# A change to a kernel

A Trainium2 kernel in raw Bass. Each change is traced through the code before it is run; then its result is given, and at the end why.

## The kernel

This version passes the check below. Parts that the changes do not touch are left out, as marked.

~~~python
from contextlib import ExitStack
import concourse.bass as bass
from concourse import mybir
F32 = mybir.dt.float32
I32 = mybir.dt.int32
U32 = mybir.dt.uint32
ALU = mybir.AluOpType
ACT = mybir.ActivationFunctionType
AX = mybir.AxisListType.X
P = 128
MUL = 64
HEADS = 8
# ... lines 13 to 15 left out
G = 16
# ... lines 17 to 20 left out
class Signal:
    def __init__(self, sem, unit=1, lead=0):
        self.sem, self.unit, self.lead = sem, unit, lead
    def credit(self, eng):
        eng.sem_inc(self.sem, self.lead * self.unit)
    def of(self, n):
        return (n + (self.lead + 1)) * self.unit
def wait(eng, signal, n):
    eng.wait_ge(signal.sem, signal.of(n))
class Kernel:
    pass
def program(nc, t, out):
    N, D = t["x"].shape
    E = t["src"].shape[0]
    NT = (N + P - 1) // P
    LAST = N - (NT - 1) * P
    NPAD = NT * P
    NB = (E + P * G - 1) // (P * G)
    ELAST = (E - (NB - 1) * P * G) // G
    assert NT == NB and NT % 2 == 1 and ELAST * G == E - (NB - 1) * P * G
    with ExitStack() as ctx:
# ... lines 42 to 44 left out
        k.N, k.D, k.E, k.NT, k.LAST, k.NPAD, k.NB, k.ELAST = N, D, E, NT, LAST, NPAD, NB, ELAST
        k.NEXP = t["L0_ffn_gate_w"].shape[1]
        k.FF = t["L0_ffn_w1"].shape[2]
        k.CAP = max(1, -(-5 * N // (4 * k.NEXP)))
        k.acc = ctx.enter_context(nc.sbuf_tensor("acc", [P, NT, D], F32))
        k.ident = ctx.enter_context(nc.sbuf_tensor("ident", [P, P], F32))
        k.ones = ctx.enter_context(nc.sbuf_tensor("ones", [P, P], F32))
        k.stats = ctx.enter_context(nc.sbuf_tensor("stats", [P, NT, 6], F32))
        k.weight = ctx.enter_context(nc.sbuf_tensor("weight", [P, NT], F32))
        k.back = ctx.enter_context(nc.sbuf_tensor("back", [P, NT], F32))
        k.ytab = dram(k, "ytab", [NPAD, D], F32)
        k.sctab = dram(k, "sctab", [NPAD, D], F32)
        k.xtab = dram(k, "xtab", [NT, P, D], F32)
        k.qtab = dram(k, "qtab", [NT, P, D], F32)
        k.tables = [dram(k, f"table{j}", [N + P, CNT + 1], F32) for j in range(TABLES)]
        k.srcp = dram(k, "srcp", [NB, P, G], I32)
        k.dstp = dram(k, "dstp", [NB, P, G], I32)
        k.shp = dram(k, "shp", [NB, P, G * 4], F32)
        k.attrp = dram(k, "attrp", [NB, P, G * 8], F32)
        k.buf = dram(k, "buf", [k.NEXP * k.CAP + NPAD, D], F32)
        k.ybuf = dram(k, "ybuf", [k.NEXP * k.CAP, D], F32)
# ... lines 66 to 71 stand in the diff
        stage_gnn(k)
        stage_route(k)
        stage_experts(k)
        stage_combine(k)
def new_sem(k, c, name):
    k.used.append(c.enter_context(k.nc.semaphore(name)))
    return k.used[-1]
def clear_semaphores(k):
    with k.nc.Block() as block:
        @block.gpsimd
        def _(pool):
            for s in k.used:
                pool.sem_clear(s)
    k.used = []
def dram(k, name, shape, dt):
    return k.nc.dram_tensor(name, shape, dt).ap()
def permuted_rows(w):
    for d in range(3):
        yield (d + 1) // 2, MUL * ((d + 1) % 2), w[MUL + d::3]
# ... lines 91 to 96 stand in the diff
    nc.vector.tensor_tensor(tmp[:, :], tmp[:, :], var[:, :], ALU.mult).then_inc(done, 1)
    dve.wait_ge(done, n + 2)
    nc.vector.scalar_tensor_tensor(out=rstd[:, :], in0=tmp[:, :], scalar=1.5, in1=rstd[:, :], op0=ALU.add, op1=ALU.mult).then_inc(done, 1)
    dve.wait_ge(done, n + 3)
def constants(k):
    nc = k.nc
    with ExitStack() as c:
        zeroed = new_sem(k, c, "c_zeroed")
        with nc.Block() as block:
            @block.gpsimd
            def _(pool):
                nc.gpsimd.memset(k.ident[:, :], 0.0)
                nc.gpsimd.memset(k.ones[:, :], 1.0).then_inc(zeroed, 1)
                pool.wait_ge(zeroed, 1)
                nc.gpsimd.affine_select(out=k.ident[:, :], in_=k.ident[:, :], compare_op=ALU.not_equal, fill=1.0,
                                        base=0, pattern=[[-1, P]], channel_multiplier=1)
def stage_nodes(k):
    nc, t, NT, D, N, LAST, NPAD = k.nc, k.t, k.NT, k.D, k.N, k.LAST, k.NPAD
# ... lines 115 to 117 left out
    FILL = 1024
    with ExitStack() as c:
        def sb(name, shape, dt=F32):
            return c.enter_context(nc.sbuf_tensor("n_" + name, shape, dt))
        def bank(name):
            return c.enter_context(nc.psum_tensor("n_" + name, [P, 512], F32))
        def sem(name):
            return new_sem(k, c, "n_" + name)
        stats, mv, mean = sb("stats", [P, NT, 6]), sb("mv", [P, NT, 4]), sb("mean", [P, NT])
        rstd, shift, grow = sb("rstd", [P, NT]), sb("shift", [P, NT]), sb("grow", [P, NT])
        vare, root = sb("vare", [P, NT]), sb("root", [P, NT])
        xp, xt = sb("xp", [P, 2, D]), sb("xt", [P, 2, 2, P])
        wq, wk, wv = sb("wq", [P, 2, D]), sb("wk", [P, 2, D]), sb("wv", [P, 2, D])
        wg = sb("wg", [P, 2, 2, P])
        low, exps = sb("low", [P, 2, D]), sb("exps", [P, 2, D])
        qlow, qexps, qf = sb("qlow", [P, 2, D]), sb("qexps", [P, 2, D]), sb("qf", [P, 2, D])
        kf, vf = sb("kf", [P, 2, D]), sb("vf", [P, 2, 2, P + 1])
        ysc = sb("ysc", [P, 2, 2, D])
        mask = sb("mask", [P, P])
        zer = sb("zer", [P, FILL])
        padsrc, padzero = sb("padsrc", [P, G], I32), sb("padzero", [P, G], I32)
        pT = [bank("pT0"), bank("pT1")]
# ... lines 140 to 146 stand in the diff
        xT_done = Signal(sem("xT_done"), lead=LEAD)
        xt_ready = Signal(sem("xt_ready"), lead=LEAD)
        prod_k = Signal(sem("prod_k"), lead=LEAD)
        prod_v = Signal(sem("prod_v"), lead=LEAD)
        prod_q = Signal(sem("prod_q"), lead=LEAD)
        prod_y = Signal(sem("prod_y"), lead=LEAD)
        k_low, k_exp, k_feat = (Signal(sem(s), lead=LEAD) for s in ("k_low", "k_exp", "k_feat"))
        q_low, q_exp, q_feat = (Signal(sem(s), lead=LEAD) for s in ("q_low", "q_exp", "q_feat"))
        v_copied = Signal(sem("v_copied"), lead=LEAD)
        y_copied = Signal(sem("y_copied"), lead=LEAD)
        grown = Signal(sem("grown"), lead=LEAD)
        kv_added = Signal(sem("kv_added"), lead=LEAD)
        xt_stored = [Signal(sem(f"xt_stored{j}"), 16, lead=1) for j in range(2)]
        stored = [Signal(sem(f"stored{j}"), 48, lead=1) for j in range(2)]
        masked, ln_ready = sem("masked"), sem("ln_ready")
        def tiles(eng, tile):
            tile(0, 0, 0, 2)
            tile(1, 1, 0, 2)
            with eng.Fori(0, (NT - 5) // 2) as i:
# ... lines 166 to 172 left out
        whole = (NB - 1) * P * G
        for name, to, w in (("src", k.srcp, 1), ("dst", k.dstp, 1), ("edge_attr_4", k.shp, 4), ("edge_attr_8", k.attrp, 8)):
# ... lines 175 to 178 left out
            edges.append((to[0:NB - 1].rearrange("b p f -> (b p) f"), flat.rearrange(pat, p=P, g=G)))
            pat = "(p g) -> p g" if w == 1 else "(p g) f -> p (g f)"
            edges.append((to[NB - 1, 0:ELAST, :], rest.rearrange(pat, g=G)))
        fills = []
        for tab in k.tables:
            flat = tab.rearrange("r c -> (r c)")
            total = ZR * (CNT + 1)
            chunk = P * FILL
            at = 0
            while at < total:
                n = min(chunk, total - at)
                w = n // P
                fills.append((flat[at:at + w * P].rearrange("(p w) -> p w", p=P), zer[:, 0:w]))
                at += w * P
                if n - w * P:
                    r = n - w * P
                    fills.append((flat[at:at + r].rearrange("(p w) -> p w", p=1), zer[0:1, 0:r]))
                    at += r
        LAID = len(edges) + len(fills) + 4
        with nc.Block() as block:
            @block.sync
            def _(sp):
                for i in range(NT // XT):
                    a, b = i * XT, min((i + 1) * XT, NT - 1)
# ... lines 203 to 208 stand in the diff
                                 xt[:, j, :, :].rearrange("p a b -> p (a b)")).then_inc(xt_stored[j].sem, 16)
                    wait(sp, q_feat, n)
                    sp.dma_start(k.qtab[bass.ds(n, 1), :, :].rearrange("a p d -> p (a d)"), qf[:, j, :]).then_inc(stored[j].sem, 16)
                    wait(sp, y_copied, n)
                    rows = bass.ds(n * P, P)
                    sp.dma_start(k.ytab[rows, :], ysc[:, j, 0, :]).then_inc(stored[j].sem, 16)
                    sp.dma_start(k.sctab[rows, :], ysc[:, j, 1, :]).then_inc(stored[j].sem, 16)
                for x in stored + xt_stored:
                    x.credit(sp)
                tiles(sp, tile)
                for x in (stored, xt_stored):
# ... lines 220 to 230 stand in the diff
                pool.wait_ge(memsets, 2)
                for x in x_in[:-1]:
                    pool.wait_ge(x, 16)
                for to, of in edges:
                    pool.dma_start(to, of).then_inc(laid, 16)
                for i, (to, of) in enumerate(fills):
                    wait(pool, prod_k, i * (NT - 8) // len(fills))
                    pool.dma_start(to, of).then_inc(laid, 16)
                tail = P - ELAST
                pool.dma_start(k.srcp[NB - 1, ELAST:P, :], padsrc[ELAST:P, :]).then_inc(laid, 16)
                pool.dma_start(k.dstp[NB - 1, ELAST:P, :], padzero[ELAST:P, :]).then_inc(laid, 16)
                pool.dma_start(k.shp[NB - 1, ELAST:P, :], zer[ELAST:P, 0:G * 4]).then_inc(laid, 16)
                pool.dma_start(k.attrp[NB - 1, ELAST:P, :], zer[ELAST:P, 0:G * 8]).then_inc(laid, 16)
# ... lines 244 to 308 left out
            def _(act):
                for s in (xp_ready, k_exp, q_exp, v_copied, y_copied):
                    s.credit(act)
                for w, to in ((t["L0_mix_Wq"], wq), (t["L0_mix_Wk"], wk), (t["L0_mix_Wv"], wv)):
                    for chunk, p0, rows in permuted_rows(w):
                        act.dma_start(to[p0:p0 + MUL, chunk, :], rows).then_inc(w_in, 16)
                act.wait_ge(memsets, 1)
                for m, (s, v) in enumerate(((t["L0_gnn_w1_s"], t["L0_gnn_w1_v"]), (t["L0_gnn_wsc_s"], t["L0_gnn_wsc_v"]))):
                    for chunk in range(2):
                        for h in range(2):
                            w = s if (chunk, h) == (0, 0) else v
                            act.dma_start(wg[h * MUL:(h + 1) * MUL, chunk, m, h * MUL:(h + 1) * MUL], w).then_inc(w1_in, 16)
# ... lines 321 to 351 left out
            def _(pe):
# ... lines 353 to 355 left out
                pe.wait_ge(w_in, 16 * 12)
                pe.wait_ge(w1_in, 16 * 8)
# ... lines 358 to 365 left out
                def add_kv(n, j, rows):
                    wait(pe, k_feat, n)
                    wait(pe, v_copied, n)
                    for ch in range(2):
                        m = nc.tensor.matmul(pKV[:, ch * (P + 1):(ch + 1) * (P + 1)], kf[0:rows, j, ch * P:(ch + 1) * P],
                                             vf[0:rows, j, ch, :], start=False, stop=True, skip_group_check=True)
# ... lines 372 to 400 left out
def stage_edges(k):
    nc, t, NB, N, D = k.nc, k.t, k.NB, k.N, k.D
    DUOS = G // 2
    TILES = NB * G
    AHEAD = 2
    BUFS = 4
    with ExitStack() as c:
        def sb(name, shape, dt=F32):
            return c.enter_context(nc.sbuf_tensor("e_" + name, shape, dt))
        def bank(name):
            return c.enter_context(nc.psum_tensor("e_" + name, [P, 512], F32))
        def sem(name):
            return new_sem(k, c, "e_" + name)
        srcI, dstI = sb("srcI", [P, 2, G], I32), sb("dstI", [P, 2, G], I32)
        sh, attr = sb("sh", [P, 2, G, 4]), sb("attr", [P, 2, G * 8])
        srcf, eq = sb("srcf", [P, 2, G]), sb("eq", [P, 2, G, P])
        cnt, rows = sb("cnt", [P, 2, G]), sb("rows", [P, 2, G], I32)
        flag, away = sb("flag", [P, G]), sb("away", [P, G])
# ... lines 419 to 426 stand in the diff
        wbd = sb("wbd", [P, BUFS, 2, P])
        te, ev = sb("te", [P, 2, 2, MUL]), sb("ev", [P, 2, 2, 3, MUL])
        ev2 = sb("ev2", [P, 2, 2, MUL])
        ev3 = sb("ev3", [P, 2, 2, MUL])
        msg = sb("msg", [P, BUFS, 2, 4, 2, MUL])
# ... lines 432 to 438 stand in the diff
        attr_turned, attrT_ready = Signal(sem("attr_turned")), Signal(sem("attrT_ready"))
        up = Signal(sem("up"))
        up_silu = Signal(sem("up_silu"), lead=LEAD)
        src_rows = Signal(sem("src_rows"))
        equal = Signal(sem("equal"), lead=LEAD)
        counted, flagged, rows_ready = Signal(sem("counted"), lead=LEAD), Signal(sem("flagged")), Signal(sem("rows_ready"))
        block_done = Signal(sem("block_done"), lead=LEAD)
        w_done = Signal(sem("w_done"), lead=LEAD)
        wac_ready = Signal(sem("wac_ready"), lead=LEAD)
        y_in = [Signal(sem(f"y_in{s}"), 16) for s in range(YSLOTS)]
        ev_ready, te_ready, ev2_ready, ev3_ready = (Signal(sem(s), lead=LEAD) for s in ("ev_ready", "te_ready", "ev2_ready", "ev3_ready"))
        msg_ready = Signal(sem("msg_ready"), lead=LEAD)
        summed = Signal(sem("summed"), lead=LEAD)
        total_ready = Signal(sem("total_ready"), lead=LEAD)
        added = [Signal(sem(f"added{j}"), 16, lead=2) for j in range(TABLES)]
# ... lines 454 to 457 left out
        def over_blocks(eng, body):
            body(0, 0, 0, 0, True)
            with eng.Fori(0, (NB - 3) // 2) as i:
                for j in range(2):
                    body(i * 2 + (j + 1), (j + 1) % 2, i + j, i + 1, False)
            body(NB - 2, 1, (NB - 3) // 2, (NB - 1) // 2, False)
            body(NB - 1, 0, (NB - 1) // 2, None, False)
        def duo_before(b, j, d):
            return (b, j, d - 1) if d else (b - 1, 1 - j, DUOS - 1)
        def duo_ahead(b, j, d):
            return (b, j, d + AHEAD) if d + AHEAD < DUOS else (b + 1, 1 - j, d + AHEAD - DUOS)
        def duo_of(b, d):
            return b * DUOS + d
        with nc.Block() as block:
# ... lines 472 to 486 stand in the diff
                    sp.wait_ge(block_done.sem, block_done.of(b - 2))
                    for to, of in ((srcI, k.srcp), (dstI, k.dstp), (attr, k.attrp)):
                        sp.dma_start(to[:, j, :], of[bass.ds(b, 1)].rearrange("a p f -> p (a f)")).then_inc(loaded[j], 16)
                    sp.dma_start(sh[:, j].rearrange("p g f -> p (g f)"),
                                 k.shp[bass.ds(b, 1)].rearrange("a p f -> p (a f)")).then_inc(loaded[j], 16)
                    mix.load(sp, b, j)
                with sp.Fori(0, NB // 2) as i:
                    for j in range(2):
                        load(i * 2 + j, j)
                        sp.dma_start(flat[:, bass.ds(i * (2 * ZW) + j * ZW, ZW)], zeros[:, :]).then_inc(zeros_in, 16)
                load(NB - 1, 0)
                sp.dma_start(flat[:, (NB - 1) * ZW:], zeros[:, 0:flat.shape[1] - (NB - 1) * ZW]).then_inc(zeros_in, 16)
                sp.wait_ge(zeros_in, 16 * NB)
            @block.gpsimd
# ... lines 501 to 508 stand in the diff
                pool.wait_ge(consts, 2)
                nc.gpsimd.affine_select(out=later[:, :], in_=later[:, :], compare_op=ALU.is_ge, fill=1024.0,
                                        base=0, pattern=[[-1, P]], channel_multiplier=1).then_inc(consts, 1)
                for j in range(TABLES):
                    for h in range(2):
                        rows_ = slice(N + h * P // 2, N + (h + 1) * P // 2)
                        pool.dma_start(k.tables[j][rows_, 0:MUL], zspare[:, :]).then_inc(added[j].sem, 16)
                def gather(j, g):
                    pool.indirect_dma_start(y[:, g % YSLOTS, :], None, k.ytab,
                                            bass.IndirectOffsetOnAxis(ap=dstI[:, j, g:g + 1], axis=0)).then_inc(y_in[g % YSLOTS].sem, 16)
                def scatter(b, j, d):
                    for u in range(2):
                        g = 2 * d + u
                        tab = g % TABLES
                        before = b * (G // TABLES) + (g // TABLES - 1)
                        pool.wait_ge(added[tab].sem, added[tab].of(before))
                        wait(pool, total_ready, b * G + g)
                        pool.sem_inc(paced, 1)
                        pool.indirect_dma_start(k.tables[tab], bass.IndirectOffsetOnAxis(ap=rows[:, j, g:g + 1], axis=0),
                                                total[:, g % OSLOTS, :], None, compute_op=ALU.add).then_inc(added[tab].sem, 16)
                def body(b, j, own, turn, first):
                    for d in range(DUOS):
                        wait(pool, msg_ready, duo_of(b, d))
                        pool.sem_inc(paced, 1)
                        for u in range(2):
                            g = 2 * d + u + YSLOTS
                            if g < G:
                                gather(j, g)
                            elif turn is not None:
                                if g == G:
                                    pool.wait_ge(loaded[1 - j], turn * 64 + 64)
                                    pool.sem_inc(paced, 1)
                                gather(1 - j, g - G)
# ... lines 542 to 547 left out
                scatter(NB - 1, 0, DUOS - 1)
# ... lines 549 to 552 left out
            def _(act):
                for s in (wac_ready, total_ready, up_silu):
                    s.credit(act)
                mix.credit_act(act)
                def silu(to, of, scale, n):
                    wait(act, up, n)
                    nc.scalar.activation(to, of, ACT.Silu, scale=scale).then_inc(up_silu.sem, 1)
# ... lines 560 to 577 left out
                def totals(b, j, d):
                    if d == 0:
                        wait(act, rows_ready, b)
                    for u in range(2):
                        g = 2 * d + u
                        n = b * G + g
                        slot = g % OSLOTS
                        a = added[g % TABLES]
                        if not (isinstance(b, int) and b == 0 and g < OSLOTS):
                            act.wait_ge(a.sem, a.of(b * (G // TABLES) + (g // TABLES - OSLOTS // TABLES)))
# ... lines 588 to 590 left out
                def body(b, j, own, turn, first):
                    for d in range(DUOS):
                        if turn is not None or d + AHEAD < DUOS:
                            scaled(*duo_ahead(b, j, d))
                        mix.act(act, b, j, d, first)
                        if turn is not None and 1 <= d < 6:
                            prep(b + 1, 1 - j, d - 1)
                        if not (first and d == 0):
                            totals(*duo_before(b, j, d))
                act.wait_ge(fc_ready, 1)
                for s in range(5):
                    prep(0, 0, s)
                for d in range(AHEAD):
                    scaled(0, 0, d)
                over_blocks(act, body)
                totals(NB - 1, 0, DUOS - 1)
                for d in range(DUOS):
                    mix.act(act, NB, 1, d, last=True)
            @block.vector
# ... lines 610 to 616 stand in the diff
                    for to, of, by in ((0, 0, 0.125), (1, 2, 0.125), (2, 1, 0.125), (3, 3, 0.125 * 3 ** -0.5)):
                        m = nc.vector.tensor_scalar(fc3[s, h, to * MUL:(to + 1) * MUL], fc3r[s, of * MUL:(of + 1) * MUL], by, None, ALU.mult)
                nc.vector.tensor_copy(spare[:, :], spare_i[:, :]).then_inc(fc_ready, 1)
                dve.wait_ge(fc_ready, 1)
                def prep(b, j, step, turn):
                    if step == 0:
                        dve.wait_ge(loaded[j], turn * 64 + 64)
                        nc.vector.tensor_copy(srcf[:, j, :], srcI[:, j, :]).then_inc(src_float.sem, 1)
                    elif step in (3, 4, 5, 6):
                        q = step - 3
                        n = b * 4 + q
                        wait(dve, src_rows, n)
                        g = slice(4 * q, 4 * q + 4)
                        nc.vector.tensor_tensor(eq[:, j, g, :], pA[:, :].rearrange("p (g i) -> p g i", g=4),
# ... lines 631 to 638 left out
                    elif step == 7:
                        wait(dve, counted, b * 4 + 3)
                        nc.vector.tensor_scalar(flag[:, :], cnt[:, j, :], 1000.0, None, ALU.is_ge)
                        nc.vector.tensor_tensor(away[:, :], spare[:, :].to_broadcast([P, G]), srcf[:, j, :], ALU.subtract).then_inc(flagged.sem, 1)
# ... lines 643 to 645 left out
                        nc.vector.tensor_tensor(rows[:, j, :], srcf[:, j, :], away[:, :], ALU.add).then_inc(rows_ready.sem, 1)
                def messages(b, j, d):
                    n, par = duo_of(b, d), d % 2
                    s0 = (2 * d) % YSLOTS
                    for u in range(2):
                        dve.wait_ge(y_in[s0 + u].sem, y_in[s0 + u].of(b * (G // YSLOTS) + (2 * d) // YSLOTS))
# ... lines 652 to 672 left out
                mix.credit_dve(dve)
                for s in range(8):
                    prep(0, 0, s, 0)
                def body(b, j, own, turn, first):
                    for d in range(DUOS):
# ... lines 678 to 681 left out
                        mix.dve(dve, b, j, d, first)
                    wait(dve, msg_ready, duo_of(b, DUOS - 1))
                    dve.sem_inc(block_done.sem, 1)
                over_blocks(dve, body)
                for d in range(DUOS):
                    mix.dve(dve, NB, 1, d, last=True)
            @block.tensor
            def _(pe):
                for s in (w_done, summed):
                    s.credit(pe)
                mix.credit_pe(pe)
                pe.wait_ge(fc_ready, 1)
                def prep(b, j, step, turn):
# ... lines 695 to 698 left out
                    elif step in (1, 2):
# ... lines 700 to 703 left out
                        for q in range(4):
                            m = nc.tensor.matmul(pH[:, q * P:(q + 1) * P], fc1[:, 4 * h + q, :], attrT[:, :], start=True, stop=True)
                        m.then_inc(up.sem, 1)
                    elif step in (3, 4):
                        h = step - 3
                        wait(pe, up_silu, b * 4 + h + 1)
                        nc.tensor.matmul(pH[:, :], fc2[:, :], h1[:, h * 512:(h + 1) * 512], start=True, stop=True).then_inc(up.sem, 1)
# ... lines 711 to 721 left out
                def weights(b, j, d):
# ... lines 723 to 726 left out
                    for u in range(2):
                        m = nc.tensor.matmul(pW[d % 2][:, u * D:(u + 1) * D], h2[:, j, d * P:(d + 1) * P], fc3[:, u, :], start=True, stop=True)
                    m.then_inc(w_done.sem, 1)
                def sums(b, j, d):
                    n = duo_of(b, d)
                    wait(pe, msg_ready, n)
                    for u in range(2):
                        tile = b * G + 2 * d + u
# ... lines 735 to 737 left out
                def body(b, j, own, turn, first):
                    for d in range(DUOS):
                        if turn is not None or d + AHEAD < DUOS:
# ... lines 741 to 745 left out
                        mix.pe(pe, b, j, d, own, first)
                for s in range(8):
                    prep(0, 0, s, 0)
                for d in range(AHEAD):
                    weights(0, 0, d)
                over_blocks(pe, body)
                sums(NB - 1, 0, DUOS - 1)
                for d in range(2):
                    mix.pe(pe, NB, 1, d, 0, last=True)
        clear_semaphores(k)
class Mix:
    def __init__(self, k, c):
        self.k, nc, t, D = k, k.nc, k.t, k.D
        def sb(name, shape, dt=F32):
# ... lines 760 to 768 stand in the diff
        self.ve, self.sd, self.rs, self.nb = sb("ve", [P, 2]), sb("sd", [P, 2]), sb("rs", [P, 2]), sb("nb", [P, 2])
        self.mlp = sb("mlp", [P, D])
# ... lines 771 to 777 stand in the diff
        self.den_eps, self.den_inv, self.msg_T = s("den_eps"), s("den_inv"), s("msg_T")
        self.projected, self.stat, self.aggr, self.var_eps = s("projected"), s("stat"), s("aggr"), s("var_eps")
        self.sqrt, self.rstd, self.shift = s("sqrt"), s("rstd"), s("shift")
        self.normed, self.turned, self.turned_ready = s("normed"), s("turned"), s("turned_ready")
        self.hidden, self.hid_ready, self.mlp_out = s("hidden", LEAD), s("hid_ready", LEAD), s("mlp_out")
        self.mlp_kept = s("mlp_kept", LEAD)
# ... lines 784 to 807 stand in the diff
        sp.wait_ge(self.hidden.sem, self.hidden.of(n * 2 - 3))
        sp.dma_start(self.x[:, j, :, :].rearrange("p a b -> p (a b)"),
                     self.k.xtab[bass.ds(n, 1)].rearrange("a p d -> p (a d)")).then_inc(self.x_in[j], 16)
# ... lines 811 to 817 stand in the diff
        nc, k, D = self.k.nc, self.k, self.k.D
        def hidden(n, j, half):
            for m_ in (2 * half, 2 * half + 1):
                for ch in range(4):
                    x = self.x[:, j, ch, :] if ch < 2 else self.mT[:, ch - 2, :]
                    m = nc.tensor.matmul(self.bank(j)[:, m_ * P:(m_ + 1) * P], self.w1[:, ch, m_ * P:(m_ + 1) * P], x,
                                         start=ch == 0, stop=ch == 3)
            m.then_inc(self.hidden.sem, 1)
        if d == 0:
            if not first:
                wait(pe, self.hid_ready, (n - 1) * 2)
                hidden(n - 1, 1 - j, 1)
                wait(pe, self.turned_ready, n - 1)
            if not last:
                wait(pe, self.q_in, n)
# ... lines 833 to 837 left out
        elif d == 1 and not first:
            wait(pe, self.hid_ready, (n - 1) * 2 + 1)
            for ch in range(4):
                m = nc.tensor.matmul(self.bank(1 - j)[:, 0:D], self.hid[:, ch, :], self.w2[:, ch, :], start=ch == 0, stop=ch == 3)
            m.then_inc(self.mlp_out.sem, 1)
        elif d == 2 and not last:
            wait(pe, self.msg_T, n)
            for ch in range(2):
                m = nc.tensor.matmul(self.bank(j)[:, 0:D], self.msgT[:, ch, :], self.wm[:, ch, :], start=ch == 0, stop=ch == 1)
            m.then_inc(self.projected.sem, 1)
        elif d == 6:
            wait(pe, self.normed, n)
            pe.wait_ge(self.mlp_kept.sem, self.mlp_kept.of(n - 1))
            for ch in range(2):
                m = nc.tensor.transpose(self.bank(1 - j)[:, ch * P:(ch + 1) * P], self.mn[:, ch * P:(ch + 1) * P], k.ident[:, :])
            m.then_inc(self.turned.sem, 1)
        elif d == 7:
            wait(pe, self.turned_ready, n)
            pe.wait_ge(self.x_in[j], x_turn * 16 + 16)
# ... lines 857 to 863 stand in the diff
        if d == 1 and not last:
            pM = self.bank(j)
            wait(dve, self.attended, n)
            dve.wait_ge(self.acc_done.sem, self.acc_done.of(n - 2))
            nc.vector.tensor_scalar_add(self.den[:, :], pM[:, 0:D], ATT_EPS).then_inc(self.den_eps.sem, 1)
            wait(dve, self.den_eps, n)
            nc.vector.reciprocal(self.rden[:, :], self.den[:, :]).then_inc(self.den_inv.sem, 1)
            wait(dve, self.den_inv, n)
            nc.vector.tensor_tensor(self.msgT[:, :, :].rearrange("p a b -> p (a b)"), pM[:, D:2 * D], self.rden[:, :], ALU.mult).then_inc(self.msg_T.sem, 1)
        elif d == 3:
            if not last:
                wait(dve, self.projected, n)
                m = nc.vector.bn_stats(self.st[:, 0, :], self.bank(j)[:, 0:D])
# ... lines 877 to 893 left out
        elif d == 7 and not first:
            a = k.acc[:, bass.ds(n - 1, 1), :].rearrange("p a d -> p (a d)")
            wait(dve, self.out_normed, n - 1)
            nc.vector.tensor_tensor(a, a, self.b2[:, :], ALU.add).then_inc(self.gained.sem, 1)
            nc.vector.tensor_tensor(self.o2[:, :], self.o1[:, :], self.g2[:, :], ALU.mult).then_inc(self.acc_msg.sem, 1)
# ... lines 899 to 904 left out
    def act(self, act, n, j, d, first=False, last=False):
        nc, D = self.k.nc, self.k.D
        which = slice(1 if last else 0, 1 if first else 2)
# ... lines 908 to 927 left out
        elif d == 7 and not last:
            wait(act, self.turned, n)
            for ch in range(2):
                m = nc.scalar.activation(self.mT[:, ch, :], self.bank(1 - j)[:, ch * P:(ch + 1) * P], ACT.Identity,
                                         scale=self.g1[:, ch:ch + 1], bias=self.b1[:, ch:ch + 1])
            m.then_inc(self.turned_ready.sem, 1)
def stage_gnn(k):
    nc, t, NT, D, N = k.nc, k.t, k.NT, k.D, k.N
# ... lines 936 to 938 left out
    with ExitStack() as c:
        def sb(name, shape, dt=F32):
            return c.enter_context(nc.sbuf_tensor("g_" + name, shape, dt))
        def bank(name):
            return c.enter_context(nc.psum_tensor("g_" + name, [P, 512], F32))
        def sem(name):
            return new_sem(k, c, "g_" + name)
# ... lines 946 to 948 left out
        w2r, w2 = sb("w2r", [P, 2, MUL]), sb("w2", [P, 2, MUL])
# ... lines 950 to 954 left out
        w_in, loaded, ready = sem("w_in"), [sem("loaded0"), sem("loaded1")], sem("ready")
        sc_in = [sem("sc_in0"), sem("sc_in1")]
        s = lambda name: Signal(sem(name), lead=T + 1)
        summed, turned, turned_ready, through, with_sc = (s(x) for x in (
            "summed", "turned", "turned_ready", "through", "with_sc"))
        s = lambda name: Signal(sem(name), lead=LEAD)
        counted, degree, rooted, dn_ready, squares, eps_in, rms_ready, inv_ready, gained, added, stats_done = (s(x) for x in (
            "counted", "degree", "rooted", "dn_ready", "squares", "eps_in", "rms_ready", "inv_ready", "gained", "added", "stats_done"))
        def groups(eng, body):
            with eng.Fori(0, NG // 2) as i:
# ... lines 965 to 967 left out
        with nc.Block() as block:
            @block.sync
            def _(sp):
# ... lines 971 to 977 left out
                for to, of in ((0, "L0_gnn_w2_s"), (1, "L0_gnn_w2_v")):
                    sp.dma_start(w2r[:, to, :], t[of]).then_inc(w_in, 16)
                sp.dma_start(gain[:, 0:MUL], t["L0_gnn_g_s"].partition_broadcast(P)).then_inc(w_in, 16)
                sp.dma_start(gv[:, :], t["L0_gnn_g_v"].partition_broadcast(P)).then_inc(w_in, 16)
# ... lines 982 to 1009 left out
            def _(dve):
                for x in (counted, degree, dn_ready, with_sc, squares, eps_in, inv_ready, gained):
                    x.credit(dve)
                dve.wait_ge(w_in, 64)
                nc.vector.tensor_scalar(w2[:, :, :], w2r[:, :, :], (2.0 * MUL) ** -0.5, None, ALU.mult)
# ... lines 1015 to 1111 left out
            def _(pe):
# ... lines 1113 to 1122 left out
                def product(q, j, u):
# ... lines 1124 to 1126 left out
                    for ch in range(4):
                        m = nc.tensor.matmul(pG[p][:, ch * MUL:(ch + 1) * MUL], nT[:, p, ch, :], w2[:, min(ch, 1), :], start=True, stop=True)
# ... lines 1129 to 1137 left out
def stage_route(k):
    nc, t, NT, D, N = k.nc, k.t, k.NT, k.D, k.N
# ... lines 1140 to 1144 left out
    with ExitStack() as c:
        def sb(name, shape, dt=F32):
            return c.enter_context(nc.sbuf_tensor("r_" + name, shape, dt))
        def bank(name):
            return c.enter_context(nc.psum_tensor("r_" + name, [P, 512], F32))
        def sem(name):
            return new_sem(k, c, "r_" + name)
# ... lines 1152 to 1165 left out
        rows = sb("rows", [P, NT], I32)
        before = sb("before", [P, P])
        pT, pL = [bank("pT0"), bank("pT1")], [bank("pL0"), bank("pL1")]
        pC, pS = bank("pC"), bank("pS")
        w_in, set_up, masks, ln_steps, linked, rooted, ln_ready = (sem(x) for x in (
            "w_in", "set_up", "masks", "ln_steps", "linked", "rooted", "ln_ready"))
        scattered = sem("scattered")
        s = lambda name: Signal(sem(name), lead=2 * T)
        ts_ready, turned, turned_ready, gated = (s(x) for x in ("ts_ready", "turned", "turned_ready", "gated"))
        s = lambda name: Signal(sem(name), lead=LEAD)
        tn_kept, logit, centred, expd, chosen, counted, rows_ready = (s(x) for x in (
            "tn_kept", "logit", "centred", "expd", "chosen", "counted", "rows_ready"))
        def groups(eng, body):
            with eng.Fori(0, NG // 2) as i:
# ... lines 1180 to 1182 left out
        with nc.Block() as block:
            @block.sync
            def _(sp):
                for ch in range(2):
                    sp.dma_start(gw[:, ch, :], t["L0_ffn_gate_w"][ch * P:(ch + 1) * P, :]).then_inc(w_in, 16)
                sp.dma_start(gb[:, :], t["L0_ffn_gate_b"].partition_broadcast(P)).then_inc(w_in, 16)
            @block.gpsimd
            def _(pool):
# ... lines 1191 to 1202 left out
                for n in range(NT):
                    if n % T == 0:
                        wait(pool, rows_ready, n // T)
                    pool.indirect_dma_start(k.buf, bass.IndirectOffsetOnAxis(ap=rows[:, n:n + 1], axis=0), tn[:, n, :], None)\
# ... lines 1207 to 1209 left out
            def _(dve):
# ... lines 1211 to 1234 left out
                dve.wait_ge(w_in, 48)
# ... lines 1236 to 1242 left out
                def body(q, j, last):
                    done = [0]
                    def link(m):
                        done[0] += 1
                        m.then_inc(linked, 1)
                        dve.wait_ge(linked, q * LINKS + done[0])
# ... lines 1249 to 1288 left out
                    nc.vector.tensor_tensor(rows[:, tiles], total[:, :], spare[:, tiles], ALU.add).then_inc(rows_ready.sem, 1)
                    assert done[0] == LINKS, done
# ... lines 1291 to 1329 left out
            def _(pe):
                for x in (turned, gated, counted):
                    x.credit(pe)
                pe.wait_ge(w_in, 48)
# ... lines 1334 to 1373 left out
def stage_experts(k):
    nc, t, D, FF, CAP = k.nc, k.t, k.D, k.FF, k.CAP
    M = FF // P
    R = (CAP + P - 1) // P
# ... lines 1378 to 1381 left out
    with ExitStack() as c:
        def sb(name, shape, dt=F32):
            return c.enter_context(nc.sbuf_tensor("x_" + name, shape, dt))
        def bank(name):
            return c.enter_context(nc.psum_tensor("x_" + name, [P, 512], F32))
        def sem(name):
            return new_sem(k, c, "x_" + name)
        w1, w2 = sb("w1", [P, 2, 2, FF]), sb("w2", [P, 2, M, D])
        b1, b2 = sb("b1", [P, 2, M]), sb("b2", [P, 2, D])
# ... lines 1391 to 1394 left out
        s = lambda name, unit=1: Signal(sem(name), unit, lead=LEAD)
# ... lines 1396 to 1401 left out
        LOADS = 2 + 1 + M + 1 + 2
        QT = R // 2
        def experts(eng, *steps):
            with eng.Fori(0, k.NEXP // 2) as i:
# ... lines 1406 to 1408 left out
        with nc.Block() as block:
            @block.sync
            def _(sp):
                sp.wait_ge(zeroed, 1)
                def load(e, j, turn):
                    sp.wait_ge(out_ready.sem, out_ready.of(e - 2))
                    for ch in range(2):
                        sp.dma_start(w1[:, j, ch, :], t["L0_ffn_w1"][bass.ds(e, 1), ch * P:(ch + 1) * P, :].rearrange("a p f -> p (a f)"))\
                            .then_inc(loaded[j], 16)
                    sp.dma_start(w2[:, j, :, :], t["L0_ffn_w2"][bass.ds(e, 1)].rearrange("a (m p) d -> p (a m) d", p=P)).then_inc(loaded[j], 16)
                    for m in range(M):
                        sp.dma_start(b1[:, j, m:m + 1], t["L0_ffn_b1"][bass.ds(e, 1), m * P:(m + 1) * P].rearrange("a p -> p a")).then_inc(loaded[j], 16)
                    sp.dma_start(b2[:, j, :], t["L0_ffn_b2"][bass.ds(e, 1), :].rearrange("a d -> (a d)").partition_broadcast(P)).then_inc(loaded[j], 16)
# ... lines 1422 to 1436 left out
            def _(act):
                hid_ready.credit(act)
                def hide(e, j, turn):
                    for m in range(M):
                        for h, (a, b) in enumerate(halves):
                            wait(act, hidden, e * 2 * M + 2 * m + h)
                            nc.scalar.activation(hid[:, m, a:b], pH[h][:, 0:b - a], ACT.Relu, bias=b1[:, j, m:m + 1]).then_inc(hid_ready.sem, 1)
                experts(act, hide)
            @block.vector
            def _(dve):
# ... lines 1447 to 1452 left out
                def add_b2(e, j, turn_):
                    dve.wait_ge(stored.sem, stored.of(e - 1))
                    for r in range(R):
                        wait(dve, out, e * R + r)
                        nc.vector.tensor_tensor(yo[:, r, :], pY[r % 2][:, 0:D], b2[:, j, :], ALU.add).then_inc(row_tile.sem, 1)
# ... lines 1458 to 1468 left out
            def _(pe):
                for x in (turned, hidden, out):
                    x.credit(pe)
                def turn(e, j, e_turn):
                    pe.wait_ge(loaded[j], (e_turn + 1) * 16 * LOADS)
# ... lines 1474 to 1480 left out
                def up(e, j):
                    wait(pe, turned_ready, e * QT + QT - 1)
                    for m_ in range(M):
                        for h, (a, b) in enumerate(halves):
                            pe.wait_ge(hid_ready.sem, hid_ready.of(e * 2 * M + 2 * m_ + h - 2))
                            for ch in range(2):
                                m = nc.tensor.matmul(pH[h][:, 0:b - a], w1[:, j, ch, m_ * P:(m_ + 1) * P], xT[:, j, ch, a:b], start=ch == 0, stop=ch == 1)
                            m.then_inc(hidden.sem, 1)
                def down(e, j):
                    wait(pe, hid_ready, e * 2 * M + 2 * M - 1)
                    for r in range(R):
                        n = P if r < R - 1 else RL
                        pe.wait_ge(row_tile.sem, row_tile.of(e * R + r - 2))
                        for m_ in range(M):
                            m = nc.tensor.matmul(pY[r % 2][0:n, 0:D], hid[:, m_, r * P:r * P + n], w2[:, j, m_, :], start=m_ == 0, stop=m_ == M - 1)
# ... lines 1496 to 1508 left out
def stage_combine(k):
    nc, NT, D, N, LAST = k.nc, k.NT, k.D, k.N, k.LAST
# ... lines 1511 to 1513 left out
    with ExitStack() as c:
        def sb(name, shape, dt=F32):
            return c.enter_context(nc.sbuf_tensor("o_" + name, shape, dt))
        def sem(name):
            return new_sem(k, c, "o_" + name)
# ... lines 1519 to 1521 left out
        rows = sb("rows", [P, NT], I32)
        consts, rows_ready = sem("consts"), sem("rows_ready")
        got = [sem(f"got{q}") for q in range(NG)]
        s = lambda name: Signal(sem(name))
# ... lines 1526 to 1530 left out
        with nc.Block() as block:
# ... lines 1532 to 1543 left out
            def _(pool):
                pool.wait_ge(rows_ready, 1)
                for n in range(NT):
                    pool.indirect_dma_start(y[:, n, :], None, k.ybuf, bass.IndirectOffsetOnAxis(ap=rows[:, n:n + 1], axis=0)).then_inc(got[n // T], 16)
# ... lines 1548 to 1559 left out
            def _(dve):
                nc.vector.tensor_copy(rows[:, :], k.back[:, :]).then_inc(rows_ready, 1)
                nc.vector.memset(zeros[:, :], 0.0).then_inc(consts, 1)
                dve.wait_ge(consts, 1)
# ... lines 1564 to 1579 left out
_INS = ['x', 'src', 'dst', 'edge_attr_4', 'edge_attr_8', 'L0_gnn_w1_s', 'L0_gnn_w1_v', 'L0_gnn_wsc_s', 'L0_gnn_wsc_v',
        'L0_gnn_w2_s', 'L0_gnn_w2_v', 'L0_gnn_fc_w1', 'L0_gnn_fc_w2', 'L0_gnn_fc_w3', 'L0_gnn_g_s', 'L0_gnn_g_v',
        'L0_mix_Wq', 'L0_mix_Wk', 'L0_mix_Wv', 'L0_mix_Wm', 'L0_mix_W1', 'L0_mix_W2', 'L0_mix_g1', 'L0_mix_b1',
        'L0_mix_g2', 'L0_mix_b2', 'L0_ffn_gate_w', 'L0_ffn_gate_b', 'L0_ffn_w1', 'L0_ffn_b1', 'L0_ffn_w2', 'L0_ffn_b2']
def kernel(**inputs):
# ... lines 1585 to 1590 left out
    for name in _INS:
        a = _np.ascontiguousarray(inputs[name])
        arrays[f"in_{name}"] = a
        aps[name] = nc.dram_tensor(f"in_{name}", a.shape, _mybir.dt.from_np(a.dtype), kind="ExternalInput").ap()
    out = nc.dram_tensor("out_0", inputs["x"].shape, _mybir.dt.float32, kind="ExternalOutput").ap()
# ... lines 1596 to 1598 left out
~~~

## The check

Each version is built for the chip and then run in the instruction-level simulator with its race detector on. The run must end, and the outputs must be finite and agree with the reference within bounds. A version can fail by a data race, a semaphore race, a deadlock, NaN or inf, wrong values, a read of memory that it has not written, or a refusal by the build. The simulator fills memory that was never written with NaN and refuses most reads of bytes that still belong to an earlier tile. The race detector takes semaphore waits and drains, with what follows from them, as order. Queue order serves between TensorE's matmuls and transposes, except in the row-tile case below; on another engine it does not order a compute instruction's write after an earlier compute instruction's read, whatever the distance. It also counts as data races, when nothing orders them, two engines on one PSUM bank and 32-partition quadrant, reads included; two matmuls from different row tiles of one tiling mode into one bank and quadrant; and two Pool instructions in which different Q7 cores both read or both write the same 16 partitions, the cores being counted from each operand's start partition. A wait on an engine's compute instruction covers its earlier compute instructions. Most reads of SBUF or PSUM bytes last written under another tensor's name are refused, padding included.

## Change 1, to the kernel above

~~~diff
--- before.py
+++ after.py
@@ -66,6 +66,7 @@
         with ExitStack() as mix:
             k.KV = mix.enter_context(nc.sbuf_tensor("KV", [P, 2, P], F32))
             k.KS = mix.enter_context(nc.sbuf_tensor("KS", [P, 2, P], F32))
+            edge_weights(k, mix)
             constants(k)
             stage_nodes(k)
             stage_edges(k)
@@ -91,6 +92,40 @@
     yield 0, 0, w[0:MUL]
 def vectors_first(row):
     return row[..., MUL:].rearrange("... (u d) -> ... d u", d=3)
+def edge_weights(k, c):
+    D, DUOS = k.D, G // 2
+    def sb(name, shape):
+        return c.enter_context(k.nc.sbuf_tensor(name, shape, F32))
+    k.fc1, k.fc2, k.fc3r = sb("fc1", [P, DUOS, P]), sb("fc2", [P, P]), sb("fc3r", [P, D])
+    k.wm, k.w1, k.w2 = sb("wm", [P, 2, D]), sb("w1", [P, 4, 2 * D]), sb("w2", [P, 4, D])
+    k.g1, k.b1, k.g2, k.b2 = sb("g1", [P, 2]), sb("b1", [P, 2]), sb("g2", [P, D]), sb("b2", [P, D])
+def load_edge_weights(k, eng, done):
+    t, D, DUOS = k.t, k.D, G // 2
+    loads = []
+    for q in range(DUOS):
+        for h in range(2):
+            r = (2 * q + h) * 8
+            loads.append((k.fc1[r:r + 8, q, h * MUL:(h + 1) * MUL], t["L0_gnn_fc_w1"]))
+    for h in range(2):
+        s = slice(h * MUL, (h + 1) * MUL)
+        loads.append((k.fc2[s, s], t["L0_gnn_fc_w2"]))
+        loads.append((k.fc3r[s, :], t["L0_gnn_fc_w3"]))
+    for ch in range(2):
+        loads.append((k.wm[:, ch, :], t["L0_mix_Wm"][ch * P:(ch + 1) * P, :]))
+    for chunk, p0, rows in permuted_rows(t["L0_mix_W1"][0:D, :]):
+        loads.append((k.w1[p0:p0 + MUL, chunk, :], rows))
+    for ch in range(2):
+        loads.append((k.w1[:, 2 + ch, :], t["L0_mix_W1"][D + ch * P:D + (ch + 1) * P, :]))
+    for ch in range(4):
+        loads.append((k.w2[:, ch, :], t["L0_mix_W2"][ch * P:(ch + 1) * P, :]))
+    for to, of in ((k.g1, "L0_mix_g1"), (k.b1, "L0_mix_b1")):
+        for ch in range(2):
+            loads.append((to[:, ch:ch + 1], t[of][ch * P:(ch + 1) * P].rearrange("(p a) -> p a", a=1)))
+    for to, of in ((k.g2, "L0_mix_g2"), (k.b2, "L0_mix_b2")):
+        loads.append((to[:, :], t[of].partition_broadcast(P)))
+    for to, of in loads:
+        eng.dma_start(to, of).then_inc(done, 16)
+    return len(loads)
 def refine_rstd(nc, dve, rstd, var, tmp, done, n):
     nc.vector.scalar_tensor_tensor(out=tmp[:, :], in0=rstd[:, :], scalar=-0.5, in1=rstd[:, :], op0=ALU.mult, op1=ALU.mult).then_inc(done, 1)
     dve.wait_ge(done, n + 1)
@@ -140,7 +175,7 @@
         pK, pV, pQ, pY, pKV = bank("pK"), bank("pV"), bank("pQ"), bank("pY"), bank("pKV")
         XT = 7
         x_in = [sem(f"x_in{i}") for i in range(NT // XT)]
-        w_in, w1_in, laid = sem("w_in"), sem("w1_in"), sem("laid")
+        w_in, w1_in, laid, ahead_in = sem("w_in"), sem("w1_in"), sem("laid"), sem("ahead_in")
         memsets, x_zeroed, rooted, statd, meant = (sem(s) for s in (
             "memsets", "x_zeroed", "rooted", "statd", "meant"))
         xp_ready = Signal(sem("xp_ready"), lead=LEAD)
@@ -203,6 +238,8 @@
                     sp.dma_start(acc[:, a:b, :], t["x"][a * P:b * P].rearrange("(t p) d -> p t d", p=P)).then_inc(x_in[i], 16)
                 sp.wait_ge(x_zeroed, 1)
                 sp.dma_start(acc[0:LAST, NT - 1, :], t["x"][(NT - 1) * P:N]).then_inc(x_in[-1], 16)
+                sp.wait_ge(memsets, 2)
+                ahead_loads = load_edge_weights(k, sp, ahead_in)
                 def tile(n, j, turn, ahead):
                     wait(sp, xt_ready, n)
                     sp.dma_start(k.xtab[bass.ds(n, 1), :, :].rearrange("a p d -> p (a d)"),
@@ -220,11 +257,14 @@
                     wait(sp, x[0], NT // 2)
                     wait(sp, x[1], NT // 2 - 1)
                 sp.wait_ge(laid, 16 * LAID)
+                sp.wait_ge(ahead_in, 16 * ahead_loads)
             @block.gpsimd
             def _(pool):
                 nc.gpsimd.memset(acc[:, NT - 1, :], 0.0).then_inc(x_zeroed, 1)
                 nc.gpsimd.memset(wg[:, :, :, :], 0.0).then_inc(memsets, 1)
                 nc.gpsimd.memset(vf[:, :, :, P:P + 1], 1.0)
+                nc.gpsimd.memset(k.fc1[:, :, :], 0.0)
+                nc.gpsimd.memset(k.fc2[:, :], 0.0)
                 nc.gpsimd.memset(padzero[:, :], 0)
                 nc.gpsimd.memset(zer[:, :], 0.0)
                 nc.gpsimd.iota(padsrc[:, :], pattern=[[0, G]], base=N, channel_multiplier=1).then_inc(memsets, 1)
@@ -419,8 +459,7 @@
         spare, spare_i = sb("spare", [P, 1]), sb("spare_i", [P, 1], I32)
         later = sb("later", [P, P])
         junk = sb("junk", [P, 4, P])
-        fc1, fc2, fc3 = sb("fc1", [P, DUOS, P]), sb("fc2", [P, P]), sb("fc3", [P, 2, D])
-        fc3r = sb("fc3r", [P, D])
+        fc1, fc2, fc3, fc3r = k.fc1, k.fc2, sb("fc3", [P, 2, D]), k.fc3r
         attrT, h1, h2 = sb("attrT", [P, P]), sb("h1", [P, DUOS * P]), sb("h2", [P, 2, DUOS * P])
         y = sb("y", [P, YSLOTS, D])
         wac = sb("wac", [P, BUFS, 2, P])
@@ -432,7 +471,7 @@
         total = sb("total", [P, OSLOTS, CNT + 1])
         pA, pH, pW, pO = bank("pA"), bank("pH"), [bank("pW0"), bank("pW1")], [bank("pO0"), bank("pO1")]
         mix = Mix(k, c)
-        consts, w_in, fc_ready = sem("consts"), sem("w_in"), sem("fc_ready")
+        consts, fc_ready = sem("consts"), sem("fc_ready")
         paced = sem("paced")
         loaded = [sem("loaded0"), sem("loaded1")]
         src_float = Signal(sem("src_float"))
@@ -472,15 +511,6 @@
             @block.sync
             def _(sp):
                 sp.wait_ge(consts, 1)
-                for q in range(DUOS):
-                    for h in range(2):
-                        r = (2 * q + h) * 8
-                        sp.dma_start(fc1[r:r + 8, q, h * MUL:(h + 1) * MUL], t["L0_gnn_fc_w1"]).then_inc(w_in, 16)
-                for h in range(2):
-                    s = slice(h * MUL, (h + 1) * MUL)
-                    sp.dma_start(fc2[s, s], t["L0_gnn_fc_w2"]).then_inc(w_in, 16)
-                    sp.dma_start(fc3r[s, :], t["L0_gnn_fc_w3"]).then_inc(w_in, 16)
-                mix.load_weights(sp)
                 rows = k.NEXP * k.CAP
                 flat = k.buf[0:rows].rearrange("r d -> (r d)").rearrange("(p w) -> p w", p=P)
                 def load(b, j):
@@ -501,8 +531,6 @@
             def _(pool):
                 nc.gpsimd.memset(zspare[:, :], 0.0)
                 nc.gpsimd.memset(zeros[:, :], 0.0)
-                nc.gpsimd.memset(fc1[:, :, :], 0.0)
-                nc.gpsimd.memset(fc2[:, :], 0.0)
                 nc.gpsimd.memset(fc3[:, :, :], 0.0).then_inc(consts, 1)
                 nc.gpsimd.iota(spare_i[:, :], pattern=[[0, 1]], base=N, channel_multiplier=1)
                 nc.gpsimd.memset(later[:, :], 1.0).then_inc(consts, 1)
@@ -610,7 +638,6 @@
             def _(dve):
                 for s in (block_done, equal, counted, ev_ready, te_ready, ev2_ready, ev3_ready, msg_ready):
                     s.credit(dve)
-                dve.wait_ge(w_in, 16 * (2 * DUOS + 4))
                 dve.wait_ge(consts, 3)
                 for h in range(2):
                     s = slice(h * MUL, (h + 1) * MUL)
@@ -760,9 +787,7 @@
             return c.enter_context(nc.sbuf_tensor("m_" + name, shape, dt))
         def sem(name):
             return new_sem(k, c, "m_" + name)
-        self.wm, self.w1, self.w2 = sb("wm", [P, 2, D]), sb("w1", [P, 4, 2 * D]), sb("w2", [P, 4, D])
-        self.g1, self.b1 = sb("g1", [P, 2]), sb("b1", [P, 2])
-        self.g2, self.b2 = sb("g2", [P, D]), sb("b2", [P, D])
+        self.wm, self.w1, self.w2, self.g1, self.b1, self.g2, self.b2 = k.wm, k.w1, k.w2, k.g1, k.b1, k.g2, k.b2
         self.q, self.x = sb("q", [P, D]), sb("x", [P, 2, 2, P])
         self.den, self.rden, self.msgT = sb("den", [P, D]), sb("rden", [P, D]), sb("msgT", [P, 2, P])
         self.st, self.mv = sb("st", [P, 2, 6]), sb("mv", [P, 2, 2])
@@ -771,7 +796,7 @@
         self.mn, self.mT, self.hid = sb("mn", [P, D]), sb("mT", [P, 2, P]), sb("hid", [P, 4, P])
         self.o1, self.o2 = sb("o1", [P, D]), self.den
         self.pM = [c.enter_context(nc.psum_tensor(f"m_pM{i}", [P, 512], F32)) for i in range(2)]
-        self.w_in, self.q_in = sem("w_in"), Signal(sem("q_in"), 16)
+        self.q_in = Signal(sem("q_in"), 16)
         self.x_in = [sem("x_in0"), sem("x_in1")]
         s = lambda name, lead=0: Signal(sem(name), lead=lead)
         self.attended = s("attended", LEAD)
@@ -784,24 +809,6 @@
         self.out_normed, self.gained, self.acc_msg = s("out_normed", LEAD), s("gained"), s("acc_msg")
         self.acc_done = s("acc_done", LEAD)
         self.aggregates = sem("aggregates")
-    def load_weights(self, sp):
-        t, D = self.k.t, self.k.D
-        n = 0
-        for to, of in ((self.wm, t["L0_mix_Wm"]),):
-            for ch in range(2):
-                sp.dma_start(to[:, ch, :], of[ch * P:(ch + 1) * P, :]).then_inc(self.w_in, 16)
-        for chunk, p0, rows in permuted_rows(t["L0_mix_W1"][0:D, :]):
-            sp.dma_start(self.w1[p0:p0 + MUL, chunk, :], rows).then_inc(self.w_in, 16)
-        for ch in range(2):
-            sp.dma_start(self.w1[:, 2 + ch, :], t["L0_mix_W1"][D + ch * P:D + (ch + 1) * P, :]).then_inc(self.w_in, 16)
-        for ch in range(4):
-            sp.dma_start(self.w2[:, ch, :], t["L0_mix_W2"][ch * P:(ch + 1) * P, :]).then_inc(self.w_in, 16)
-        for to, of in ((self.g1, "L0_mix_g1"), (self.b1, "L0_mix_b1")):
-            for ch in range(2):
-                sp.dma_start(to[:, ch:ch + 1], t[of][ch * P:(ch + 1) * P].rearrange("(p a) -> p a", a=1)).then_inc(self.w_in, 16)
-        for to, of in ((self.g2, "L0_mix_g2"), (self.b2, "L0_mix_b2")):
-            sp.dma_start(to[:, :], t[of].partition_broadcast(P)).then_inc(self.w_in, 16)
-    LOADS = 2 + 4 + 2 + 4 + 4 + 2
     def load(self, sp, n, j):
         sp.wait_ge(self.attended.sem, self.attended.of(n - 1))
         sp.dma_start(self.q[:, :], self.k.qtab[bass.ds(n, 1)].rearrange("a p d -> p (a d)")).then_inc(self.q_in.sem, 16)
@@ -811,7 +818,6 @@
     def credit_pe(self, pe):
         self.attended.credit(pe)
         self.hidden.credit(pe)
-        pe.wait_ge(self.w_in, 16 * self.LOADS)
     def bank(self, j):
         return self.pM[j]
     def pe(self, pe, n, j, d, x_turn, first=False, last=False):
@@ -857,7 +863,6 @@
             hidden(n, j, 0)
     def credit_dve(self, dve):
         self.acc_done.credit(dve)
-        dve.wait_ge(self.w_in, 16 * self.LOADS)
     def dve(self, dve, n, j, d, first=False, last=False):
         nc, k, D = self.k.nc, self.k, self.k.D
         which = slice(1 if last else 0, 1 if first else 2)
~~~

### Trace

Step 1, the hunks in order.
- `program`: calls `edge_weights(k, mix)` after KV and KS, before `constants`.
- New `edge_weights`: allocates fc1, fc2, fc3r, wm, w1, w2, g1, b1, g2, b2 in SBUF. New `load_edge_weights`: issues their DMAs, each incrementing `done` by 16.
- `stage_nodes`: new semaphore `ahead_in`. SP waits `memsets` 2, issues the loads, and at the end waits `16 * ahead_loads`. Pool gains two memsets, on k.fc1 and k.fc2.
- `stage_edges`: fc1, fc2, fc3r become aliases; `w_in` goes; the SP loads, two Pool memsets and the DVE wait on `w_in` go.
- `Mix`: weights become aliases; its `w_in`, `load_weights`, `LOADS` and the PE and DVE waits go.

Step 2, lifetime. Do the new tensors live until their last read? They are entered on `mix`, which encloses `constants`, `stage_nodes` and `stage_edges`. `stage_gnn(k)` stands at the outer indentation, after `mix` closes. The visible readers are in `stage_edges` and `Mix`. The handles are the same objects in both stages, so writes and reads are under one name. The names "fc1", "w1", "b1" and the rest do not meet the printed "n_", "e_", "m_", "x_" names or acc, ident, ones, stats, weight, back, KV, KS.

Step 3, space. With D = 256 (two chunks of 128) the new bytes per partition are: fc1 8*128*4 = 4096, fc2 512, fc3r 1024, wm 2048, w1 8192, w2 4096, g1 and b1 16, g2 and b2 2048. That is 22032. In `stage_edges` the same bytes only move from one context to another. In `stage_nodes` they are new. NT is not printed, but `NT // XT` loads that end at `NT - 1` need NT mod 7 to be 0 or 1, and NT is odd. With NT = 63, acc is 64512. The node tensors are mostly 2048-byte pairs: xp, xt, wq, wk, wv, wg, low, exps, qlow, qexps, qf, kf at 2048 each (24576), vf 2064, ysc 4096, zer 4096, and a few KiB of statistics. Around 130 KB comes out with the new tensors, far from the 208 KiB usable. No PSUM is added.

Step 4, zeroing before the DMA. Can a load into fc1 land before its memset? Pool issues `memset(wg).then_inc(memsets, 1)`, the vf memset, k.fc1, k.fc2, padzero, zer, then `iota(padsrc...).then_inc(memsets, 1)`. SP has `sp.wait_ge(memsets, 2)`, so it needs the iota's completion. A wait on an engine's compute instruction covers its earlier compute instructions, so both fc memsets are done before the first `eng.dma_start`. Each core writes its own 16 partitions and all operands start at partition 0, so the Pool memsets do not overlap across cores. The value 1 comes from wg and 2 from iota, in one engine's order; ACT's wait for 1 still means wg. No ambiguity enters.

Step 5, does the new SP wait stall anything in a circle? SP first issues the x loads, then waits `x_zeroed` from Pool's first instruction, then `memsets` 2. The printed Pool lines leading to the iota contain no wait. Pool's own later waits are on `memsets` 2, which its own wg memset and iota raise, on `x_in[:-1]`, whose DMAs SP issued before the new wait, and on `prod_k`, which comes later. SP then reaches the credits for `stored` and `xt_stored` and `tiles`. No edge runs back.

Step 6, the count. fc1: 8*2 = 16. fc2 and fc3r: 4, giving 20. wm: 2, giving 22. `permuted_rows` yields three times and once more: 4, giving 26. w1 upper: 2, giving 28. w2: 4, giving 32. g1 and b1: 4, giving 36. g2 and b2: 2, giving 38. `return len(loads)` is 38 and the final wait is 608, exactly all increments. The Trainium skill on DMA says that partial values show nothing about which bytes landed when DMAs share a semaphore; only the total is waited on here, so everything has landed.

Step 7, coverage of the bytes. fc1: memset whole, then rows r = (2q+h)*8, from 0 through 120, 8 partitions each, in disjoint places. fc2: memset whole, two diagonal blocks of 64. fc3r: partitions 0:64 and 64:128, both filled, D columns. w1: chunks 0 and 1 by the four permuted pieces ((0,64), (1,0), (1,64), (0,0)), chunks 2 and 3 directly. wm, w2, g1, b1, g2, b2 are whole. Nothing is read unwritten. The DMAs are plain fp32 copies from SP without a cast, the same shapes as those removed.

Step 8, order into `stage_edges`. What replaces the removed waits? SP cannot leave the nodes Block before `sp.wait_ge(ahead_in, 16 * ahead_loads)`. The later stage's instructions lie in another Block. The Block boundary is taken here as a join of the engines. The DMAs, which a mere engine join would not cover, are covered by the explicit wait. The end of `stage_nodes`, where its semaphores should be cleared, is left out; `ahead_in` is made by the same `sem` helper and so is in `k.used`, and has no increment outstanding after that wait.

Step 9, did a removed wait also order something else? DVE's `w_in` wait stood before `dve.wait_ge(consts, 3)`. The fc3 memset carries consts 1, `later` the second, the affine_select the third; DVE's writes to fc3 come after 3, so the memset precedes them. Pool still has `pool.wait_ge(consts, 2)`. SP's `consts` 1 follows zeros and zspare in Pool's order, so the reads of `zeros` are covered. PE still waits `fc_ready` 1, which DVE's `tensor_copy(spare...)` raises after the fc3 tensor_scalars. ACT reads g1 and b1 with no wait on loading needed now, as Step 8 orders them.

Step 10, leftover references. In the printed text no `self.w_in`, `LOADS` of Mix or `mix.load_weights` remains; `LOADS` in `stage_experts` is local. `credit_act` is in left-out lines, so its body cannot be checked; nothing printed shows it using the removed semaphore. In `edge_weights`, `k.D` is set well before the call, and `G` is a module name.

Step 11, SP's earlier loads in edges. SP now starts `load(0, 0)` and the zero fills sooner. `block_done.of(b - 2)` and `attended.of(n - 1)` still hold by credits and increments from DVE and PE, which no longer depend on SP's weights. The slots written by trip 0 are fresh, and later trips keep their waits.

Step 12, weighing. No fault was found on the printed lines. The riskiest new access is the DMA into k.fc1 against Pool's memset, closed by `sp.wait_ge(memsets, 2)`; next is the read in edges without its own wait, closed by `sp.wait_ge(ahead_in, 16 * ahead_loads)` and the Block end. The residue is the unseen `credit_act`. The forecast is that the version passes.

Verdict before the run: it passes the check (chance of passing: 92 in 100).

### Result

The version passed the check.

## Why change 1 passed

A near version failed with a data race:

~~~text
RaceCondition: Single-core race (core 0)
READ(e_zeros) without proper synchronization with prior op WRITE(e_zeros) which is Pool instruction #83, but this READ is only synchronized with Pool instructions through #81. The current op is SDMA packets on HWDGE queue of SP (qSPDynamicHW) engines 0,1,2,3,4,5,6,7,8,9,10,11,12,13,14,15 (#248 on engine 0).
Prior Instruction I-1183 :  PL Memset out=[dt.float32@e_zeros_set:[[320, 128], [1, 320]]] mode=Const constant=0 
[cut]
~~~

From that version to this one:

~~~diff
--- before.py
+++ after.py
@@ -511,4 +511,5 @@
             @block.sync
             def _(sp):
+                sp.wait_ge(consts, 1)
                 rows = k.NEXP * k.CAP
                 flat = k.buf[0:rows].rearrange("r d -> (r d)").rearrange("(p w) -> p w", p=P)
~~~

The easiest break was in `stage_edges`. SP no longer loads weights there, so `sp.wait_ge(consts, 1)` looks like a leftover of the old order between the fc1 and fc2 memsets and their DMAs. Those memsets moved to `stage_nodes`, where `sp.wait_ge(memsets, 2)` precedes the loads.

The wait has a second job. SP's zero fills of `k.buf` read `zeros[:, :]`, which Pool writes with `nc.gpsimd.memset(zeros[:, :], 0.0)`. The next memset, on `fc3`, carries `then_inc(consts, 1)`. By the check's statement, a wait on an engine's compute instruction covers its earlier compute instructions, so value 1 orders the `zeros` write before SP's DMAs.

The near version differs only by lacking that wait. Its message names the READ of `e_zeros` on SP's HWDGE queue against Pool's memset, instruction #83, with order known only through #81. The entry into the Block therefore does not order SP behind this stage's memsets. The message shows this rule.

The moved weights are ordered by `sp.wait_ge(ahead_in, 16 * ahead_loads)` before SP leaves the nodes Block. The Trainium skill's DMA page says that only the full count means all data has landed.

On a chip, the near version could copy bytes into `k.buf` before they are zeroed, since engines synchronise only through semaphores; not run.

The trace in hindsight. The forecast was right. Step 9 decided it: "SP's `consts` 1 follows zeros and zspare in Pool's order, so the reads of `zeros` are covered", which is the pair the near version's message names. Step 12 ranked the fc1 load and the unguarded weight reads as riskiest and did not list this one. Recounted: 38 loads, 608 on `ahead_in`, and 22032 new bytes all hold. Step 3 rested on an assumed NT of 63, Step 8 on an unseen semaphore clear, and Step 10 on an unseen `credit_act`. The pass settles these doubts for the check: the build found space and no missing name or order was reported.

To carry over. When weight loads and their memsets move to an earlier stage, list every other buffer that each remaining or removed wait also orders, such as a zero source written by the same engine before the increment, before calling the wait redundant.
